# A change to a kernel

A Trainium2 kernel in Tile. Each change is traced through the code before it is run; then its result is given, and at the end why.

## The inputs

From the reference program:

~~~python
kernel_name = 'mk_sandwich_d1_jaxref_r4_d6f964'
~~~

The reference program's inputs, by name, type and shape:

~~~text
L0_attn_x: float32 [4, 1024, 256]
L0_attn_ln1_g: float32 [256]
L0_attn_ln1_b: float32 [256]
L0_attn_wq: float32 [256, 256]
L0_attn_wk: float32 [256, 256]
L0_attn_wv: float32 [256, 256]
L0_attn_wo: float32 [256, 256]
L0_attn_bo: float32 [256]
L0_attn_ln2_g: float32 [256]
L0_attn_ln2_b: float32 [256]
L0_attn_w_ff1: float32 [256, 1024]
L0_attn_b_ff1: float32 [1024]
L0_attn_w_ff2: float32 [1024, 256]
L0_attn_b_ff2: float32 [256]
L0_attn_w_d: float32 [256, 256]
L0_attn_b_d: float32 [256]
L0_ffn_norm_w: float32 [256]
L0_ffn_w1: float32 [1024, 256]
L0_ffn_w3: float32 [1024, 256]
L0_ffn_w2: float32 [256, 1024]
L0_ffn_gate_w: float32 [8, 256]
L0_ffn_a1: float32 [8, 16, 256]
L0_ffn_b1: float32 [8, 1024, 16]
L0_ffn_a3: float32 [8, 16, 256]
L0_ffn_b3: float32 [8, 1024, 16]
L0_ffn_a2: float32 [8, 16, 1024]
L0_ffn_b2: float32 [8, 256, 16]
~~~

## The kernel

This version passes the check below. Parts that the changes do not touch are left out, as marked.

~~~python
from contextlib import ExitStack
import concourse.bass as bass
import concourse.tile as tile
from concourse import mybir
from concourse.masks import make_identity, make_upper_triangular
from concourse._compat import with_exitstack
F32 = mybir.dt.float32
U32 = mybir.dt.uint32
I32 = mybir.dt.int32
AF = mybir.ActivationFunctionType
ALU = mybir.AluOpType
AX = mybir.AxisListType
P = 128
D = 256
DC = D // P
HEADS, DH = 4, 64
FF = 1024
FC = FF // P
E, R = 8, 16
SCALING = 2.0
DX = D + E
QK_SCALE = DH ** -0.25
NB, NTOK = 4, 1024
TB = 4
HT = TB // 2
BLK = TB * P
BPB = NTOK // BLK
NBLK = NB * BPB
GROUPS = ((0, 1), (5, 7), (2, 4), (3, 6))
CHIP = [e for g in GROUPS for e in g]
STRIP = E * R // len(GROUPS)
HALF = P // 2
CLASSES = ((0, 2), (0, 3), (1, 2), (1, 3), (0, 1), (2, 3))
SHARE = 80
WARM = 16
CODE = (0.0, 1.0, 3.0, 7.0)
KINDS = [CODE[a] + CODE[b] for a, b in (*CLASSES, (0, 0), (2, 2), (1, 1), (3, 3))]
NK = len(KINDS)
NQ = len(CLASSES) + 2
HB = BLK // 2
FIRST = [BLK * (1 + c) for c in range(len(CLASSES))] + [0, HB]
BEHIND = [r + BLK for r in FIRST[:-2]] + [HB, BLK]
REST = BLK * (1 + len(CLASSES))
ROWS = REST + NBLK * BLK + P
RW = 263
R_LO, R_HI, R_W, R_ID, R_SC, R_SH, R_LM = range(D, D + 7)
ORDER = (("H", 0, 5, None), *(("F", FIRST[c], 7, g) for c, g in enumerate(CLASSES)),
         ("G", REST, 7, None))
V_LN1G, V_LN1B, V_LN2G, V_LN2B, V_BFF2, V_NORM, V_BFF1 = 0, 2, 4, 6, 8, 10, 12
@with_exitstack
def sandwich_kernel(
    ctx: ExitStack,
    tc: tile.TileContext,
    x: bass.AP,
    vecs: bass.AP,
    wqv: bass.AP,
    wk: bass.AP,
    wo: bass.AP,
    bo: bass.AP,
    wff1: bass.AP,
    wff2: bass.AP,
    wd: bass.AP,
    bd: bass.AP,
    a13: bass.AP,
    gate: bass.AP,
    w1: bass.AP,
    w3: bass.AP,
    b1: bass.AP,
    b3: bass.AP,
    a2: bass.AP,
    w2: bass.AP,
    b2: bass.AP,
    out: bass.AP,
):
    nc = tc.nc
    PSUM = bass.MemoryType.PSUM
    wp = ctx.enter_context(tc.tile_pool(name="wp", bufs=1))
    sm = ctx.enter_context(tc.tile_pool(name="sm", bufs=2))
    xp = ctx.enter_context(tc.tile_pool(name="xp", bufs=2))
    zp = ctx.enter_context(tc.tile_pool(name="zp", bufs=2))
    sp = ctx.enter_context(tc.tile_pool(name="sp", bufs=2))
    bp = ctx.enter_context(tc.tile_pool(name="bp", bufs=1))
    x1p = ctx.enter_context(tc.tile_pool(name="x1p", bufs=2))
    gp = ctx.enter_context(tc.tile_pool(name="gp", bufs=4))
    qp = ctx.enter_context(tc.tile_pool(name="qp", bufs=2))
    mp1 = ctx.enter_context(tc.tile_pool(name="mp1", bufs=1))
    mp2 = ctx.enter_context(tc.tile_pool(name="mp2", bufs=2))
    ps = ctx.enter_context(tc.tile_pool(name="ps", bufs=2, space=PSUM))
    phh = ctx.enter_context(tc.tile_pool(name="phh", bufs=1, space=PSUM))
    pyy = ctx.enter_context(tc.tile_pool(name="pyy", bufs=1, space=PSUM))
    dr = ctx.enter_context(tc.tile_pool(name="dr", bufs=1, space=bass.MemoryType.DRAM))
    rows = dr.tile([ROWS, RW], F32, tag="rows", name="rows")
    kept = dr.tile([NBLK * BLK, RW], F32, tag="kept", name="kept")
    lines = dr.tile([NBLK + 1, 3, BLK], F32, tag="lines", name="lines")
    ident = wp.tile([P, P], F32, tag="ident", name="ident")
    make_identity(nc, ident)
    ones = wp.tile([P, P], F32, tag="ones", name="ones")
    nc.gpsimd.memset(ones, 1.0)
    neghalf = wp.tile([P, 2 * TB], F32, tag="neghalf", name="neghalf")
    nc.gpsimd.memset(neghalf, -0.5)
    eidx = mp2.tile([P, E, R], F32, tag="m0", name="eidx")
    for e in range(E):
        nc.gpsimd.memset(eidx[:, e, :], float(e))
    eidx_f = eidx.rearrange("p e r -> p (e r)")
    before = wp.tile([P, P], F32, tag="before", name="before")
    make_upper_triangular(nc, before, 1.0, diag=False)
    floors = wp.tile([P, TB, 2, 3], F32, tag="floors", name="floors")
    steps = wp.tile([P, TB, 2, 3], F32, tag="steps", name="steps")
    for g in range(3):
        nc.gpsimd.memset(floors[:, :, :, g], float(2 * g + 2))
        nc.gpsimd.memset(steps[:, :, :, g], CODE[g + 1] - CODE[g])
    kinds = wp.tile([P, TB, NK], F32, tag="kinds", name="kinds")
    for c in range(NK):
        nc.gpsimd.memset(kinds[:, :, c], KINDS[c])
    behind = wp.tile([P, TB, NQ], F32, tag="behind", name="behind")
    starts = wp.tile([P, TB, 2], F32, tag="starts", name="starts")
    for c in range(NQ):
        nc.gpsimd.memset(behind[:, :, c], float(BEHIND[c]))
    for c in range(2):
        nc.gpsimd.memset(starts[:, :, c], float(FIRST[4 + c]))
    count = sm.tile([P, TB + 1, NK], F32, tag="count", name="count")
    for c in range(NK):
        nc.gpsimd.memset(count[:, 0, c : c + 1], float(
            FIRST[c] if c < 4 else FIRST[c] - SHARE if c < 6
            else FIRST[c] - FIRST[c - 2] + SHARE if c < 8 else 0))
    short = wp.tile([P, NQ], F32, tag="short", name="short")
    nc.gpsimd.memset(short, 0.0)
    flank = wp.tile([P, 2], F32, tag="flank", name="flank")
    for k in range(4):
        for c in range(2):
            nc.gpsimd.memset(flank[k * STRIP : (k + 1) * STRIP, c : c + 1],
                             ((-1.0, 1.0), (1.0, 0.0))[k % 2][c])
    cbds = []
    for c in range(DC):
        t = wp.tile([P, P], F32, tag=f"cbd{c}", name=f"cbd{c}")
        nc.gpsimd.memset(t, 0.0)
        cbds.append(t)
    xts, zs = {}, {}
    def tokens(ap, i):
        return ap[i * BLK : (i + 1) * BLK, :].rearrange("(p t) d -> p t d", t=TB)
    def load_z(i):
        if i in (2, 3):
            zs[i] = sp.tile([P, TB, RW], F32, tag="row", name=f"z_{i}")[:, :, 0:D]
        else:
            zs[i] = zp.tile([P, TB, D], F32, tag="z", name=f"z_{i}")
        if i > 1:
            nc.sync.dma_start(out=zs[i], in_=tokens(x, i))
            return
        for t, eng in ((0, nc.sync), (HT, nc.scalar)):
            eng.dma_start(out=zs[i][:, t : t + HT, :], in_=tokens(x, i)[:, t : t + HT, :])
    def load_w(eng, src, shape, name, pattern=None, **kw):
        t = wp.tile(shape, F32, tag=name, name=name)
        eng.dma_start(out=t, in_=src.rearrange(pattern, **kw) if pattern else src)
        return t
    def load_ranks(src, name):
        t = wp.tile([P, src.shape[-1]], F32, tag=name, name=name)
        for e in range(E):
            to = CHIP.index(e) * R
            nc.sync.dma_start(out=t[to : to + R, :], in_=src[e * R : (e + 1) * R, :])
        return t
    load_z(0)
    vec = load_w(nc.sync, vecs, [P, 20], "vec")
    wqv_c = wqv.rearrange("(c p) f -> p c f", p=P)
    wq_raw = mp2.tile([P, DC, D], F32, tag="m1", name="wq_raw")
    nc.sync.dma_start(out=wq_raw, in_=wqv_c[:, :, 0:D])
    gate_s = load_w(nc.scalar, gate, [P, DC, E], "gate_s", "(c p) f -> p c f", p=P)
    wk_s = load_w(nc.scalar, wk, [P, DC, D], "wk_s", "(c p) f -> p c f", p=P)
    load_z(1)
    wv_s = wp.tile([P, DC, D], F32, tag="wv_s", name="wv_s")
    nc.scalar.dma_start(out=wv_s, in_=wqv_c[:, :, D : 2 * D])
    wo_s = load_w(nc.scalar, wo, [P, DC, D], "wo_s", "(c p) f -> p c f", p=P)
    bo_s = load_w(nc.scalar, bo.partition_broadcast(P), [P, D], "bo_s")
    wff2_s = mp1.tile([P, FC, D], F32, tag="actA", name="wff2_s")
    nc.sync.dma_start(out=wff2_s, in_=wff2.rearrange("(c p) f -> p c f", p=P))
    wd_s = wp.tile([P, DC, DX], F32, tag="wd_s", name="wd_s")
    nc.sync.dma_start(out=wd_s[:, :, 0:D], in_=wd.rearrange("(c p) f -> p c f", p=P))
    bd_s = wp.tile([P, DX], F32, tag="bd_s", name="bd_s")
    nc.sync.dma_start(out=bd_s[:, 0:D], in_=bd.partition_broadcast(P))
    load_z(2)
    wff1_s = load_w(nc.sync, wff1, [P, DC, FF], "wff1_s", "(c p) f -> p c f", p=P)
    load_z(3)
    w1_s = load_w(nc.sync, w1, [P, DC, FF], "w1_s", "(c p) f -> p c f", p=P)
    b1_s = load_ranks(b1, "b1_s")
    w3_s = load_w(nc.sync, w3, [P, DC, FF], "w3_s", "(c p) f -> p c f", p=P)
    b3_s = load_ranks(b3, "b3_s")
    w2_s = load_w(nc.sync, w2, [P, FC, D], "w2_s", "(c p) f -> p c f", p=P)
    b2_s = load_ranks(b2, "b2_s")
    held = []
    free = {"V": 0.0, "A": 0.0, "G": 0.0}
    pe, idle = [0.0], [0.0]
    homes = [(ps, "ps"), (ps, "ps"), (pyy, "py0"), (pyy, "py1"),
             *((phh, f"ph{k}{a}") for k in range(2) for a in range(2))]
    slots, last = [0.0] * len(homes), [0]
    def now():
        return pe[0] / 2400.0 + idle[0]
    def plan(engine, cost, after):
        free[engine] = max(free[engine], now(), after) + cost
        return free[engine] + 0.35
    def V(cost, after=0.0, locks=0):
        at = max(free["V"], now(), after)
        held[:] = [h for h in held if h[1] > now()]
        for begin, end in held:
            if locks and begin < at < end:
                after = at = end
                locks -= 1
        return plan("V", cost, after)
    table = ["exp"]
    def A(cost, after=0.0, of=None):
        if of and of != table[0]:
            table[0] = of
            cost += 1.3
        return plan("A", cost, after)
    def G(cost, after=0.0, holds=True):
        end = plan("G", cost, after)
        if holds:
            held.append((free["G"] - cost, free["G"]))
        return end
    later, at_end = [], {}
    def defer(key, after, cost, do):
        later.append((key, after, cost, do))
    def catch_up(key=None, soon=None, by=None):
        while later:
            if soon is not None and max(free["G"], later[0][1]) > soon:
                break
            if by is not None and max(free["G"], now(), later[0][1]) + later[0][2] > by + 0.3:
                break
            if key is not None and key not in [k for k, *_ in later]:
                break
            what, after, cost, do = later.pop(0)
            do()
            at_end[what] = G(cost, after)
    def calm():
        return free["V"] - 0.5
    def psum(name):
        last[0] = slots.index(min(slots))
        slots[last[0]] = 1e9
        pool, tag = homes[last[0]]
        return pool.tile([P, BLK], F32, tag=tag, name=name)
    def read_out(end, slot=None):
        slots[last[0] if slot is None else slot] = end
        return end
    def blk(shape, tag, name):
        return bp.tile(shape, F32, tag=tag, name=name)
    def small(shape, tag, name, bufs=None):
        return sm.tile(shape, F32, tag=tag, name=name, **({"bufs": bufs} if bufs else {}))
    def mm(out_, lhsT, rhs, start, stop, **kw):
        k, m = lhsT.shape[0], lhsT.shape[-1]
        part = "rows" if k < P else "columns" if m in (HALF, STRIP) else "all"
        pe[0] += 4 * max(rhs.shape[-1], 150) * (k if k < P else m if part != "all" else P) // P
        turn(part)
        nc.tensor.matmul(out_, lhsT=lhsT, rhs=rhs, start=start, stop=stop, **kw)
    array = ["all"]
    def turn(part):
        if part != array[0]:
            pe[0] += 900 if (array[0], part) == ("rows", "all") else 420
            array[0] = part
    def flip(out_, in_):
        turn("all")
        pe[0] += 2 * P
        nc.tensor.transpose(out_, in_, ident)
    def vcol(v, c):
        return vec[:, v + c : v + c + 1]
    def tiles(name, n=TB):
        return (small([P, n, 6], "st", f"st_{name}", 8),
                small([P, n, 2], f"mv{name[:2]}", f"mv_{name}", 6))
    def stats(t, st, mv, js, after=0.0, o=0):
        for j in js:
            nc.vector.bn_stats(out=st[:, j - o, :], in_=t[:, j, 0:D])
            nc.vector.bn_aggr(out=mv[:, j - o, :], in_=st[:, j - o, :])
            end = V(0.57, after)
        return end
    def rsqrt(mv, eps, name, after=0.0):
        n = mv.shape[1]
        a = small([P, n], "rsa", f"rsa_{name}", 8)
        r = small([P, n], "rs", f"rs_{name}", 8)
        nc.vector.tensor_scalar(a, mv[:, :, 1], eps, None, ALU.add)
        e = V(0.2, after, 1)
        catch_up(by=e)
        nc.gpsimd.tensor_tensor(r, a, neghalf[:, 0:n], ALU.pow)
        return a, r, G(1.1 if n == TB else 0.8, e)
    def rsqrt2(mv, eps, eps2, r, name, after=0.0):
        n = mv.shape[1]
        a = small([P, n], "r2a", f"r2a_{name}", 6)
        nc.vector.tensor_scalar(a, mv[:, :, 1], 1 + eps2, eps * eps2, ALU.mult, ALU.add)
        e = V(0.2, after, 1)
        catch_up(by=e)
        nc.gpsimd.tensor_tensor(r, a, neghalf[:, 0:n], ALU.pow)
        return G(1.1 if n == TB else 0.8, e)
    def less_mean(mv, r, name):
        m = small([P, mv.shape[1]], "lm", f"lm_{name}", 8)
        nc.vector.scalar_tensor_tensor(m, mv[:, :, 0], -1.0, r, ALU.mult, ALU.mult)
        return m, V(0.3, 0.0, 1)
    def normalize(dst, src, mv, r, lm, lm_end, who, o=0):
        ends = []
        for k, w in enumerate(who):
            j = o + k
            if w == "V":
                nc.vector.tensor_scalar(
                    dst[:, j, :], src[:, j, 0:D], mv[:, k, 0:1], r[:, k : k + 1],
# ... lines 300 to 309 left out
    def transposed(src, name, evacuate):
        for c in range(DC):
            pt = psum(f"pt_{name}_{c}")
            for j in range(TB):
                flip(pt[:, j * P : (j + 1) * P], src[:, j, c * P : (c + 1) * P])
            evacuate(c, pt)
            end = read_out(A(0.7, now() + 0.2))
            yield end if c == DC - 1 else 0.0
    wq_s = wp.tile([P, DC, DX], F32, tag="wq_s", name="wq_s")
    bq_s = wp.tile([P, DX], F32, tag="bq_s", name="bq_s")
    nc.gpsimd.memset(bq_s[:, D:DX], 0.0)
    wff2d_s = wp.tile([P, FC, DX], F32, tag="wff2d", name="wff2d")
    bff1_s = wp.tile([P, FC], F32, tag="bff1", name="bff1")
    def centred(dst, w, cols, name, cost):
        n = dst[0].shape[-1]
        pw = psum(name)
        for c in range(DC):
            mm(pw[:, 0:n], ones, w[:, c, cols], c == 0, c == DC - 1)
        for c in range(DC):
            nc.vector.scalar_tensor_tensor(
                dst[c], pw[:, 0:n], -1.0 / D, w[:, c, cols], ALU.mult, ALU.add
            )
            e = V(cost, now() + 0.2)
        return read_out(e)
    ARRIVE = {"z0": 3.3, "z1": 9.1, "wqv": 8.6, "wff2": 14.6, "z2": 15.0, "wff1": 18.0, "z3": 19.0, "x": 48.0}
# ... lines 335 to 346 left out
                wq_s[:, :, D + 2 * g : D + 2 * g + 2], gate_s[:, :, a : b + 1 : b - a]
            )
            V(0.1)
        yield lambda: 0 in heads
        pb = psum("pbq")
        for c in range(DC):
            mm(pb[:, 0:D], vcol(V_LN1B, c).to_broadcast([P, P]), wq_raw[:, c, :], c == 0, c == DC - 1)
        nc.vector.tensor_copy(bq_s[:, 0:D], pb[:, 0:D])
        read_out(V(0.4, now() + 0.2))
        nc.scalar.activation(wk_s[:, 0, :], wk_s[:, 0, :], AF.Copy, scale=vcol(V_LN1G, 0))
        A(0.45)
        nc.scalar.activation(wk_s[:, 1, :], wk_s[:, 1, :], AF.Copy, scale=vcol(V_LN1G, 1))
        A(0.45)
        yield 0.0
    def prepare_attn():
        yield ARRIVE["wqv"] + 1.0
        yield lambda: 0 in heads
        bv = small([P, DC], "bv", "bv", 1)
        pv = psum("pv")
        for v in range(DC):
            for c in range(DC):
                mm(pv[:, v : v + 1], wv_s[:, c, v * P : (v + 1) * P], vcol(V_LN1B, c),
                   c == 0, c == DC - 1)
        nc.vector.tensor_copy(bv, pv[:, 0:DC])
        yield read_out(V(0.15, now() + 0.2))
        pw = psum("pw")
        for v in range(DC):
            mm(pw[:, 0:D], bv[:, v : v + 1].to_broadcast([P, P]), wo_s[:, v, :], v == 0, v == DC - 1)
        nc.vector.tensor_tensor(bo_s, bo_s, pw[:, 0:D], ALU.add)
        nc.vector.tensor_scalar(bo_s, bo_s, 1.0 / HEADS, None, ALU.mult)
        read_out(V(0.8, now() + 0.2))
        for c in range(DC):
            nc.vector.tensor_scalar(wv_s[:, c, :], wv_s[:, c, :], vcol(V_LN1G, c), None, ALU.mult)
            V(0.41)
        yield 0.0
    a13_s = wp.tile([P, DC, 2 * P], F32, tag="a13_s", name="a13_s")
    a2_s = wp.tile([P, FC, P], F32, tag="a2_s", name="a2_s")
    eid = wp.tile([P, 1], F32, tag="eid", name="eid")
    eids = wp.tile([P, len(CLASSES)], F32, tag="eids", name="eids")
    def prepare_ranks():
        yield lambda: once.done and 1 in flipped
        pe_ = psum("peid")
        flip(pe_[:, 0:P], eidx_f)
        nc.vector.tensor_copy(eid, pe_[:, 0:1])
        read_out(V(0.15, now() + 0.2))
        for k, g in enumerate(CLASSES):
            for j in range(4):
                nc.gpsimd.memset(eids[j * STRIP : (j + 1) * STRIP, k : k + 1],
                                 2.0 * (g[j % 2] - j))
            G(0.3)
        nc.gpsimd.tensor_scalar(eids, eids, eid[:, 0:1], None, ALU.add)
        G(0.3)
        raw = mp1.tile([P, DC, 2 * P], F32, tag="actB", name="a13_raw")
        raw2 = mp1.tile([P, FC, P], F32, tag="actA", name="a2_raw")
        nc.sync.dma_start(out=raw, in_=a13.rearrange("(c p) f -> p c f", p=P))
        nc.sync.dma_start(out=raw2, in_=a2.rearrange("(c p) f -> p c f", p=P))
        yield now() + 8.0
        for t, r_, n in ((a13_s.rearrange("p c (a k) -> p (c a) k", a=2),
                          raw.rearrange("p c (a k) -> p (c a) k", a=2), 2 * DC), (a2_s, raw2, FC)):
            for g, (a, b) in enumerate(GROUPS):
                nc.scalar.copy(
                    t[:, :, g * STRIP : (g + 1) * STRIP].rearrange("p n (i r) -> p n i r", r=R),
                    r_.rearrange("p n (e r) -> p n e r", r=R)[:, :, a : b + 1 : b - a, :],
                )
                A(0.25 + n * STRIP / 1000.0)
            yield 0.0
    folded, sums_of = [], []
    def weight_sums():
        f = max(len(sums_of) - 1, 0)
        if not sums_of:
            pw = psum("pbf")
            sums_of.append((pw, last[0]))
        pw = sums_of[0][0]
        for c in range(DC):
            mm(pw[:, 2 * f : 2 * f + 2], wff1_s[:, c, f * P : (f + 1) * P],
               vec[:, V_LN2G + c : V_LN2B + c + 1 : V_LN2B - V_LN2G], c == 0, c == DC - 1)
        sums_of.append(f)
    def prepare_ff():
        yield ARRIVE["wff2"]
        wff2T = mp1.tile([P, DC, FF], F32, tag="actB", name="wff2T")
        for c in range(DC):
            for h in range(2):
                pt = psum(f"pwt_{c}_{h}")
                for j in range(4):
                    flip(pt[:, j * P : (j + 1) * P], wff2_s[:, h * 4 + j, c * P : (c + 1) * P])
                nc.scalar.copy(wff2T[:, c, h * BLK : (h + 1) * BLK], pt)
                e = read_out(A(0.6, now() + 0.2))
                yield 0.0
        wdT = mp2.tile([P, DC, D], F32, tag="m1", name="wdT")
        bdT = mp2.tile([P, D], F32, tag="wt", name="bdT")
        pt = psum("pwdt")
        for e_ in range(DC):
            for c in range(DC):
                flip(pt[:, e_ * D + c * P : e_ * D + (c + 1) * P], wd_s[:, c, e_ * P : (e_ + 1) * P])
        nc.scalar.copy(wdT.rearrange("p e d -> p (e d)"), pt)
        read_out(A(0.6, now() + 0.2))
        pt = psum("pbdt")
        for c in range(DC):
            flip(pt[:, c * P : (c + 1) * P], bd_s[:, c * P : (c + 1) * P])
        nc.scalar.copy(bdT, pt[:, 0:D])
        e = read_out(A(0.45, now() + 0.2))
        yield e
        pw = psum("pwdg")
        for e_ in range(DC):
            g = wq_s[:, e_, D:DX]
            for c in range(DC):
                mm(pw[:, c * E : (c + 1) * E], wdT[:, e_, c * P : (c + 1) * P], g,
                   e_ == 0 and c == 0, False, skip_group_check=True)
            mm(pw[:, DC * E : (DC + 1) * E], bdT[:, e_ * P : (e_ + 1) * P], g, False, e_ == DC - 1,
               skip_group_check=True)
        nc.vector.tensor_copy(
            wd_s[:, :, D:DX], pw[:, 0 : DC * E].rearrange("p (c e) -> p c e", e=E)
        )
        nc.vector.tensor_copy(bd_s[:, D:DX], pw[:, DC * E : (DC + 1) * E])
        yield read_out(V(0.25, now() + 0.2))
        for f in range(FC):
            pw = psum(f"pwd_{f}")
            for c in range(DC):
                mm(pw[:, 0:DX], wff2T[:, c, f * P : (f + 1) * P], wd_s[:, c, :], c == 0, c == DC - 1)
            nc.vector.tensor_copy(wff2d_s[:, f, :], pw[:, 0:DX])
            read_out(V(0.4, now() + 0.2))
            yield 0.0
        folded.append(True)
        pw = psum("pbd")
        for c in range(DC):
            mm(pw[:, 0:DX], vcol(V_BFF2, c).to_broadcast([P, P]), wd_s[:, c, :], c == 0, c == DC - 1)
        nc.vector.tensor_tensor(bd_s, bd_s, pw[:, 0:DX], ALU.add)
        read_out(V(0.4, now() + 0.2))
        yield 0.0
        yield lambda: len(sums_of) > FC
        pw, slot = sums_of[0]
        sums = pw[:, 0 : 2 * FC].rearrange("p (f k) -> p f k", k=2)
        less = small([P, FC], "lessff", "lessff", 1)
        nc.vector.tensor_scalar(less, sums[:, :, 0], -1.0 / D, None, ALU.mult)
        nc.vector.tensor_tensor(bff1_s, vec[:, V_BFF1 : V_BFF1 + FC], sums[:, :, 1], ALU.add)
        yield read_out(V(0.3, now() + 0.2), slot)
        for h in range(2):
            cols = slice(h * BLK, (h + 1) * BLK)
            pc = psum(f"pc1_{h}")
            for j in range(4):
                k = 4 * h + j
                flip(pc[:, j * P : (j + 1) * P], less[:, k : k + 1].to_broadcast([P, P]))
            for c in range(DC):
                nc.vector.scalar_tensor_tensor(
                    wff1_s[:, c, cols], wff1_s[:, c, cols], vcol(V_LN2G, c), pc, ALU.mult, ALU.add
                )
                e = V(0.69, now() + 0.2)
            read_out(e)
            yield 0.0
    rrs, qTs, norms, mixes, kmaxes, ksums, kzs, xgs = {}, {}, {}, {}, {}, {}, {}, {}
    keyed, summed, attended, stored = set(), set(), set(), {}
    zeds, heads = {}, set()
    def prelude(i):
        if i not in zs:
            load_z(i)
        z = zs[i]
        yield now() + 2.5 if i > 3 else ARRIVE[f"z{i}"]
        st, mv = tiles(f"in{i}")
        for js in ((0, 1), (2, 3)):
            yield lambda: i < 2 or free["V"] < now() + 0.5
            stats(z, st, mv, js)
        rr = rrs[i] = small([P, TB], "rr", f"rr_x{i}", 3)
        if 0 < i < 4:
            lm = small([P, TB], "lm", f"lm_z{i}", 8)
            nc.vector.tensor_scalar(lm, mv[:, :, 0], -1.0, None, ALU.mult)
            V(0.15)
            rsqrt2(mv, 1e-5, 1e-5, rr, f"x{i}")
            nc.gpsimd.tensor_tensor(lm, lm, rr, ALU.mult)
            e = G(0.5)
            norms[i] = mv
            yield lambda: 0 in heads if i == 1 else now() > e and free["A"] < now() + 1.5
            zeds[i] = normalize(z, z, mv, rr, lm, e, "AAAA")
        else:
            yield rsqrt2(mv, 1e-5, 1e-5, rr, f"x{i}")
            norms[i] = mv
            yield lambda: i < 4 or i - 2 in summed
            lm, e = less_mean(mv, rr, f"z{i}")
            zeds[i] = normalize(z, z, mv, rr, lm, e, "VAVA")
    def front(i):
        b, h = divmod(i, BPB)
        def new(what, shape):
            pool, tag = {
                1: {"hT": (bp, "h2T"), "q": (mp1, "copy"), "k0": (gp, "g"), "k1": (gp, "g")},
                0: {},
            }.get(i if i < 2 else 3 if i == 2 else i % 2 * 3, {
                "hT": (mp2, "u0"), "q": (mp2, "tT"), "k0": (mp2, "act0"), "k1": (mp2, "act1"),
            }).get(what, (bp, what))
            return pool.tile(shape, F32, tag=tag, name=f"{what}_{i}")
        yield lambda: i in zeds
        z = zs[i]
        yield zeds[i]
        hT = new("hT", [P, DC, BLK])
        def to_h(c, pt):
            nc.scalar.copy(hT[:, c, :], pt)
        for he in transposed(z, f"h{i}", to_h):
            yield 0.0
        heads.add(i)
        yield he
        yield lambda: zeroth.done
        q = new("q", [P, TB, DX])
        qsum = small([P, TB, HEADS], "qsum", f"qsum_{i}")
        q16 = q[:, :, 0:D].rearrange("p t (h d) -> p t h d", h=HEADS)
        for jj in range(0, TB, 2):
            for j in (jj, jj + 1):
                pq = psum(f"pq_{i}_{j}")
                for c in range(DC):
                    mm(pq[:, 0:DX], hT[:, c, j * P : (j + 1) * P], wq_s[:, c, :], c == 0, c == DC - 1)
                nc.vector.tensor_tensor(q[:, j, :], pq[:, 0:DX], bq_s, ALU.add)
                read_out(V(0.42, now() + 0.2))
                if i in (2, 3):
                    weight_sums()
                if j == jj:
                    yield 0.0
            qmax = small([P, 2, HEADS], "qmax", f"qmax_{i}_{jj}", 3)
            qs = q16[:, jj : jj + 2]
            nc.vector.tensor_reduce(qmax, qs, AX.X, ALU.max)
            nc.vector.tensor_tensor(
                qs, qs, qmax.unsqueeze(3).to_broadcast([P, 2, HEADS, DH]), ALU.subtract
            )
            qe = V(1.35)
            nc.scalar.activation(q[:, jj : jj + 2, 0:D], q[:, jj : jj + 2, 0:D], AF.Exp, scale=QK_SCALE)
            qe = A(0.6, qe, "exp")
            yield 0.0
        wide = small([P, TB], "wide", f"wide_{i}")
        nc.vector.reciprocal(wide, rrs[i])
        yield lambda: i < 6 or 2 * i - 11 in turned
        xgs[i] = small([P, TB, E], "xg", f"xg_{i}", 6)
        nc.vector.tensor_tensor(
            xgs[i], q[:, :, D:DX], wide.unsqueeze(2).to_broadcast([P, TB, E]), ALU.mult
        )
        V(0.3, 0.0, 1)
        if h == 0:
            kmaxes[b] = small([P, DC, BPB], "kmax", f"kmax_{b}", 3)
        kmax = kmaxes[b]
        ks = []
        for c in range(DC):
            k = new(f"k{c}", [P, BLK])
            ks.append(k)
            pk = psum(f"pk_{i}_{c}")
            for cc in range(DC):
                mm(pk, wk_s[:, cc, c * P : (c + 1) * P], hT[:, cc, :], cc == 0, cc == DC - 1)
            nc.vector.tensor_reduce(kmax[:, c, h : h + 1], pk, AX.X, ALU.max)
            nc.scalar.copy(k, pk)
            read_out(max(V(0.7, now() + 0.2), A(0.6, now() + 0.2)))
            if c == DC - 1:
                keyed.add(i)
            yield 0.0
        yield lambda: h == 0 or b in ksums
        kbias = small([P, DC], "kbias", f"kbias_{i}", 4)
        if h == 0:
            nc.vector.tensor_scalar(kbias, kmax[:, :, 0], -QK_SCALE, None, ALU.mult)
        else:
            nc.vector.tensor_reduce(kbias, kmax, AX.X, ALU.max)
            nc.vector.tensor_scalar(kbias, kbias, -QK_SCALE, None, ALU.mult)
        kb = V(0.3)
        ksum = small([P, DC], "ksum", f"ksum_{i}", 4)
        for c in range(DC):
            nc.scalar.activation(
                ks[c], ks[c], AF.Exp, bias=kbias[:, c : c + 1], scale=QK_SCALE,
                accum_out=ksum[:, c : c + 1],
            )
            ke = A(0.7, kb, "exp")
        if h == 0:
            ksums[b] = (kbias, ksum)
        else:
            kbias0, ksum0 = ksums[b]
            less = small([P, DC], "less", f"less_{b}")
            nc.vector.tensor_tensor(less, kbias, kbias0, ALU.subtract)
            nc.scalar.activation(less, less, AF.Exp)
            e = A(0.2, V(0.15), "exp")
            yield max(e, ke)
            nc.vector.tensor_tensor(ksum0, ksum0, less, ALU.mult)
            nc.vector.tensor_tensor(ksum, ksum, ksum0, ALU.add)
            nc.vector.reciprocal(ksum, ksum)
            V(0.4, max(e, ke))
        yield max(qe, calm())
        nc.vector.tensor_reduce(qsum, q16, AX.X, ALU.add)
        nc.vector.reciprocal(qsum, qsum)
        nc.vector.tensor_tensor(
            q16, q16, qsum.unsqueeze(3).to_broadcast([P, TB, HEADS, DH]), ALU.mult
        )
        yield V(2.6, 0.0, 1)
        yield lambda: i < 2 or i - 2 in attended
        qT = qp.tile([P, DC, BLK], F32, tag="qT", name=f"qT_{i}")
        qTs[i] = qT
        def to_q(c, pt):
            nc.scalar.copy(qT[:, c, :], pt)
        for _ in transposed(q, f"q{i}", to_q):
            yield 0.0
        yield lambda: i != 3 or 2 in summed
        kt = new("q", [P, TB, D])
        for jj in range(0, TB, 2):
            pt = psum(f"pkt_{i}_{jj}")
            for j in (jj, jj + 1):
                for c in range(DC):
                    flip(pt[:, (j - jj) * D + c * P : (j - jj) * D + (c + 1) * P],
                         ks[c][:, j * P : (j + 1) * P])
            nc.scalar.copy(kt[:, jj : jj + 2, :].rearrange("p t d -> p (t d)"), pt)
            end = read_out(A(0.6, now() + 0.2))
            yield 0.0
        yield end
        yield lambda: i == 0 or i - 1 in summed
        pz = psum(f"pz_{i}")
        for c in range(DC):
            for n in range(TB):
                mm(pz[:, c * D : (c + 1) * D], kt[:, n, c * P : (c + 1) * P], z[:, n, :],
                   n == 0, n == TB - 1)
        if h == 0:
            kz = mp1.tile([P, DC, D], F32, tag="kz", name=f"kz_{b}")
            kzs[b] = kz
            nc.vector.tensor_copy(kz.rearrange("p c d -> p (c d)"), pz)
# ... lines 658 to 668 left out
        zk = mix = mp1.tile([P, DC, D], F32, tag="mix", name=f"mix_{b}")
# ... lines 670 to 700 left out
    def prefill(k):
        if k == 0:
            none.append(mp2.tile([P, BLK], F32, tag="m0", name="none"))
            nc.gpsimd.memset(none[0], float(NBLK * BLK))
            G(0.6)
        m = NBLK * BLK // 4
        nc.sync.dma_start(
            out=rows[k * m : (k + 1) * m, :].rearrange("(p n) d -> p n d", p=P),
            in_=none[0][:, 0:RW].unsqueeze(1).to_broadcast([P, m // P, RW]),
        )
    SPARE = (2, 3, 6)
    AFTER = {4: 0, 5: 1, 6: 2, 7: 4}
    fed, turned, flipped, tails = set(), set(), set(), []
    def middle(i):
        pool, tag = (sp, "row") if i in SPARE else (xp, "x")
        xt = xts[i] = pool.tile([P, TB, RW], F32, tag=tag, name=f"x_{i}")
# ... lines 717 to 721 left out
        x1 = pool.tile([P, TB, D], F32, tag=tag, name=f"x1_{i}", bufs=1)
# ... lines 723 to 747 left out
        _, r, re = rsqrt(mv, 1e-5, f"x1_{i}", e)
        aside = {1: "u0", 3: "act", 5: "act"}.get(i)
        yield lambda: aside != "u0" or 2 in keyed and 3 in summed
        yield lambda: i < 2 or (i - 2 if i < 7 else i - 1) in fed
        yield lambda: aside != "act" or ranked.done
        if aside == "act":
            both = mp1.tile([P, 2 * DC, BLK], F32, tag="actA", name=f"x1T_{i}")
            x1T, h2T = both[:, 0:DC, :], both[:, DC : 2 * DC, :]
        else:
            (pool, tag), (pool2, tag2) = (
                ((mp2, "u0"), (mp2, "tT")) if i == 1 else ((mp1, "copy"), (bp, "h2T"))
            )
            x1T = pool.tile([P, DC, BLK], F32, tag=tag, name=f"x1T_{i}")
            h2T = pool2.tile([P, DC, BLK], F32, tag=tag2, name=f"h2T_{i}")
        def to_x1(c, pt):
            nc.scalar.copy(x1T[:, c, :], pt)
# ... lines 764 to 775 left out
        W = BLK // 2
        for hf in range(2):
            ts = slice(hf * W, (hf + 1) * W)
            gs = []
            if aside == "act":
                four = mp1.tile([P, FC // 2, BLK], F32, tag="actB", name=f"g_{i}_{hf}")
            for fp in range(FC // 2):
# ... lines 783 to 785 left out
                else:
                    pool, tag = (mp2, ("yacc", "wt")[fp % 2]) if i == 1 else (gp, "g")
                    g = pool.tile([P, BLK], F32, tag=tag, name=f"g_{i}_{hf}_{fp}")
                gs.append(g)
# ... lines 790 to 807 left out
            y = x1p.tile([P, HT, DX], F32, tag="y", name=f"y_{i}_{hf}")
# ... lines 809 to 829 left out
    def in_halves(rank, starts):
        both = small([P, rank.shape[1], 2], f"both{rank.shape[1]}", "both", 1)
        nc.vector.tensor_tensor(both, rank[:, :, 4:6], starts, ALU.min)
        nc.vector.tensor_tensor(rank[:, :, 6:8], rank[:, :, 6:8], rank[:, :, 8:10], ALU.add)
        nc.vector.tensor_tensor(rank[:, :, 6:8], rank[:, :, 6:8], both, ALU.add)
        V(0.3, 0.0, 3)
    gates = [0]
    def behind_gates():
        seen, late = gates[0], now() + 9.0
        yield lambda: gates[0] > seen or now() > late
    def tail(i, hf, y, mv, e):
# ... lines 841 to 875 left out
        at = sm.tile([P, TB, 8], U32, tag="at", name=f"at_{i}")
# ... lines 877 to 897 left out
        def weights():
            atf = small([P, TB, 2], "atf", f"atf_{i}")
            nc.vector.tensor_copy(atf, at[:, :, 0:2])
            e0, e1 = atf[:, :, 0], atf[:, :, 1]
            nc.vector.tensor_tensor(xt[:, :, R_LO], e0, e1, ALU.min)
            nc.vector.tensor_tensor(xt[:, :, R_HI], e0, e1, ALU.max)
            sg = small([P, TB], "sg", f"sg_{i}")
            nc.vector.tensor_tensor(sg, e1, e0, ALU.is_gt)
            nc.vector.scalar_tensor_tensor(sg, sg, 0.5, th, ALU.subtract, ALU.mult)
            nc.vector.tensor_scalar(xt[:, :, R_W], sg, 0.5, None, ALU.add)
            return V(1.2, d, 5)
        last = i == NBLK - 1
        yield e
        if last:
# ... lines 912 to 942 left out
        of = rank[:, :, 0:NQ]
# ... lines 944 to 952 left out
        to = sm.tile([P, TB], I32, tag="to", name=f"to_{i}")
# ... lines 954 to 959 left out
        catch_up(by=e)
# ... lines 961 to 964 left out
        routed[i] = G(4.4, e, False) + 3.0
        if i in (ORDER[0][2], NBLK - 1):
            if last:
                yield from behind_gates()
            cs = slice(NQ - 2 if i < NBLK - 1 else 0, NQ)
            have = small([P, 1, NK], "have", f"have_{i}", 1)
            nc.vector.tensor_copy(have, counts[i + 1][:, 0:1, :])
# ... lines 972 to 976 left out
    def normed(dst, row, end, js=range(TB)):
        ends = []
        for j in js:
            sc, sh = row[:, j, R_SC : R_SC + 1], row[:, j, R_SH : R_SH + 1]
            if j % 2 == 0:
                nc.vector.tensor_scalar(dst[:, j, :], row[:, j, 0:D], sc, sh, ALU.mult, ALU.add)
                ends.append(V(0.41, end, 1))
            else:
                nc.scalar.activation(dst[:, j, :], row[:, j, 0:D], AF.Identity, bias=sh, scale=sc)
                ends.append(A(0.6, end))
        return max(ends)
    def scatter(dst, at, src, last_row, group):
        ins = nc.gpsimd.indirect_dma_start(
            out=dst[:, :], out_offset=bass.IndirectOffsetOnAxis(ap=at, axis=0), in_=src,
            in_offset=None, bounds_check=last_row, oob_is_err=False,
        ).ins
        if group in groups:
            tc.declare_no_dep(ins, group=group, reason="no two of these rows are the same")
        groups.add(group)
        tc.add_to_no_dep_group(group, ins)
# ... lines 997 to 999 left out
    def banks(k, name):
        return [phh.tile([P, BLK], F32, tag=f"ph{k}{a}", name=f"{name}_{a}") for a in range(2)]
    def prepare(n, kind, src, pair_of=None):
        row = sp.tile([P, TB, RW], F32, tag="row", name=f"row_{n}")
        line = lines[NBLK if n == "all" else n]
        at = 0
        for w, ap in src:
# ... lines 1007 to 1012 left out
        u0 = mp2.tile([P, 2, BLK], F32, tag="u0", name=f"u0_{n}")
        t = u0.rearrange("p a n -> p (a n)").rearrange("p (t d) -> p t d", d=D)
        whose = small([P, 3, TB], "whose", f"whose_{n}")
        nc.vector.tensor_copy(whose, row[:, :, R_LO : R_W + 1].rearrange("p t c -> p c t"))
        we = V(0.2, 0.0, 1)
        te = normed(t, row, 0.0)
        to = sm.tile([P, TB], I32, tag="back", name=f"back_{n}")
        nc.vector.tensor_scalar(to, row[:, :, R_ID], 0.0, float(NBLK * BLK), ALU.max, ALU.min)
        V(0.15)
        yield we
        pm = psum(f"pm_{n}")
        flip(pm[0 : 3 * TB, 0:P], whose.rearrange("p c t -> p (c t)"))
        m0 = mp2.tile([P, BLK], F32, tag="m0", name=f"m0_{n}")
        m1 = mp2.tile([P, BLK], F32, tag="m1", name=f"m1_{n}")
        wt = mp2.tile([P, BLK], F32, tag="wt", name=f"wt_{n}")
# ... lines 1028 to 1031 left out
        def spread(dst, what, cols=slice(0, BLK)):
            nc.sync.dma_start(out=dst, in_=line[what, cols].partition_broadcast(dst.shape[0]))
        if kind == "F":
# ... lines 1035 to 1037 left out
            bw = zp.tile([P, FF], F32, tag="z", name=f"bw_{n}")
            two = gp.tile([P, BLK], F32, tag="g", name=f"aw_{n}")
# ... lines 1040 to 1061 left out
        tT = mp2.tile([P, DC, BLK], F32, tag="tT", name=f"tT_{n}")
        def to_t(c, pt):
            nc.scalar.activation(tT[:, c, :], pt, AF.Copy, scale=vcol(V_NORM, c))
        yield from transposed(t, f"s{n}", to_t)
        mine = eids[:, CLASSES.index(pair_of) :] if kind == "F" else eid
# ... lines 1067 to 1074 left out
        else:
            dm = mp2.tile([P, BLK], F32, tag="yacc", name=f"dm_{n}")
# ... lines 1077 to 1083 left out
        yield at_end[key] - 1.5
        us = [u0]
        if kind == "F":
            pu = psum(f"pu_{n}")
            for c in range(DC):
                mm(pu, aw[:, c, :], tT[:, c, :], c == 0, c == DC - 1)
            nc.vector.tensor_tensor(u0[:, 0, :], pu, m0, ALU.mult)
            e = read_out(V(0.69, now() + 0.2))
            us += [bw, b2w]
        elif kind == "H":
            pu = psum(f"pu_{n}")
            for a in range(2):
                for c in range(DC):
                    for h in range(2):
                        r = slice(h * HALF, (h + 1) * HALF)
                        mm(pu[r, a * 256 : (a + 1) * 256],
                           a13_s[:, c, a * P + h * HALF : a * P + (h + 1) * HALF],
                           tT[:, c, h * 256 : (h + 1) * 256], a == 0 and c == 0,
                           a == 1 and c == DC - 1, skip_group_check=True)
            for k, m in enumerate((m0, dm)):
                nc.vector.tensor_tensor(
                    u0[:, k, :].rearrange("p (a n) -> p a n", a=2),
                    pu.rearrange("p (a n) -> p a n", a=2),
                    m[:, 0:HB].unsqueeze(1).to_broadcast([P, 2, HB]), ALU.mult,
# ... lines 1108 to 1110 left out
        else:
            us.append(mp1.tile([P, 2, BLK], F32, tag="copy", name=f"u1_{n}"))
            for a in range(2):
                pu = psum(f"pu_{n}_{a}")
                for c in range(DC):
                    mm(pu, a13_s[:, c, a * P : (a + 1) * P], tT[:, c, :], c == 0, c == DC - 1)
                nc.vector.tensor_tensor(us[a][:, 0, :], pu, m0, ALU.mult)
                nc.vector.tensor_tensor(us[a][:, 1, :], pu, dm, ALU.mult)
                e = read_out(V(1.38, now() + 0.2))
                yield 0.0
        moe[n] = (row, to, tT, m0, m1, wt, us, e)
    W13 = ((w1_s, b1_s), (w3_s, b3_s))
    def experts(n, kind):
        row, to, tT, m0, m1, wt, us, ready = moe[n]
        low, high = slice(0, HALF), slice(HALF, P)
        strips = [slice(k * STRIP, (k + 1) * STRIP) for k in range(4)]
        def new(tag, name):
            return mp2.tile([P, BLK], F32, tag=tag, name=f"{name}_{n}")
        def base(f, ph, b, cs=range(DC)):
            fs = slice(f * P, (f + 1) * P)
            for a in range(2) if kind == "H" else (b,):
                for c in cs:
                    if kind == "H":
                        mm(ph[b][:, a * HB : (a + 1) * HB], W13[a][0][:, c, fs],
                           tT[:, c, b * HB : (b + 1) * HB], a == 0 and c == 0, False,
                           skip_group_check=True)
                    else:
                        mm(ph[b], W13[a][0][:, c, fs], tT[:, c, :], c == 0,
                           kind == "F" and c == DC - 1)
        def silu(to, h, after, cost=0.6):
            if len(fed) < NBLK:
                nc.scalar.activation(to, h, AF.Tanh, scale=0.5)
                e = A(cost, after)
                nc.vector.scalar_tensor_tensor(to, to, 1.0, h, ALU.add, ALU.mult)
                return V(cost + 0.09, e)
            nc.scalar.activation(to, h, AF.Silu)
            return A(cost, after, "silu")
        def gated(to, h3, halved, after, cost=0.69):
            gates[0] += 1
            if halved:
                nc.vector.scalar_tensor_tensor(to, to, 0.5, h3, ALU.mult, ALU.mult)
            else:
                nc.vector.tensor_tensor(to, to, h3, ALU.mult)
            return V(cost, after)
        def swiglu(h1, h3, th, after, cost=0.69):
            e = silu(th, h1, after, cost - 0.09)
            return gated(th, h3, len(fed) < NBLK, e, cost)
        def inner(f, k, ph):
            fs = slice(f * P, (f + 1) * P)
# ... lines 1160 to 1174 left out
        def down(f, acts):
            if kind == "G":
                for k in range(2):
                    mm(py[k], a2_s[:, f, :], acts[k], f == 0, f == FC - 1)
                return
            for k in range(2):
                for h, r in enumerate((low, high)):
                    mm(py[0][r, k * HB : (k + 1) * HB], a2_s[:, f, r],
                       acts[k][:, h * HB : (h + 1) * HB], f == 0 and k == 0,
                       f == FC - 1 and k == 1, skip_group_check=True)
        def mixed(f, acts, e):
            ac = halves[f // 4][:, f % 4, :]
            for k, (x0, x1, op) in enumerate((
                (acts[1], acts[0], ALU.subtract), (ac, wt, ALU.mult), (ac, acts[0], ALU.add)
            )):
                if final and f == FC - 1:
                    nc.vector.tensor_tensor(ac, x0, x1, op)
                    at_end[n, f, k] = V(0.69)
                    continue
                defer((n, f, k), e, 1.28,
                      lambda x0=x0, x1=x1, op=op: nc.gpsimd.tensor_tensor(ac, x0, x1, op))
        def halved(f, ph, turned):
# ... lines 1197 to 1207 left out
            for k, act, bank in both:
                e[k] = gated(act, bank[1], len(fed) < NBLK, e[k])
            return acts, e, read
        def down_two(f, four):
            pa = psum(f"pya_{n}_{f}")
            for k in range(4):
                g = ORDER[n][3][k % 2]
                mm(pa[strips[k], :], a2_s[:, f + k // 2, strips[g]], four[k // 2][k % 2], True, True)
            if f == 0:
                nc.vector.tensor_copy(yacc, pa)
            else:
                nc.vector.tensor_tensor(yacc, yacc, pa, ALU.add)
            return read_out(V(0.69, now() + 0.2))
        o = tT.rearrange("p c n -> p (c n)").rearrange("p (t d) -> p t d", d=D)
        po, ym, halves = None, None, {}
        final = n == len(ORDER) - 1
        def share(j):
            return po[j // 2][:, j % 2 * D : (j % 2 + 1) * D]
        def up(j, f):
            mm(share(j), halves[f // 4][:, f % 4, j * P : (j + 1) * P], w2_s[:, f, :],
               j % 2 == 0 and f == 0, False, skip_group_check=True)
# ... lines 1229 to 1243 left out
        def end(jj, m):
# ... lines 1245 to 1284 left out
            def store(j):
                if m == TB:
                    nc.gpsimd.tensor_tensor(o[:, j, :], o[:, j, :], row[:, j, 0:D], ALU.add)
                scatter(out, to[:, j : j + 1], o[:, j, :], NBLK * BLK - 1, "out")
                if j == TB - 1:
                    ended.add(n)
# ... lines 1291 to 1319 left out
        def taken():
            nonlocal py
            py = [pyy.tile([P, BLK], F32, tag=f"py{a}", name=f"py_{n}_{a}") for a in range(2)]
        def value_tiles(k):
            t = ("actA", "actB")[k]
            halves[k] = mp1.tile([P, FC // 2, BLK], F32, tag=t, name=f"{t}_{n}")
        def whole_base(f):
            if f:
                pair[0] = 1 - pair[0]
            ph = banks(pair[0], f"ph_{n}_{f}")
            for a in range(2):
                base(f, ph, a)
            return ph
# ... lines 1333 to 1383 left out
        py, fixed = None, False
        if kind == "F":
# ... lines 1386 to 1391 left out
            yacc = mp2.tile([P, BLK], F32, tag="yacc", name=f"yacc_{n}")
            e, e1, free_at = 0.0, 0.0, [0.0, 0.0]
            pend, begun = [], None
            for f in range(FC):
# ... lines 1396 to 1413 left out
                if f and f % 2 == 0:
                    yield max(made, e - 1.4)
                    down_two(f - 2, pend)
                    pend = []
                elif alone and f < FC - 1:
                    yield max(free_at[1 - mine], e - 1.2)
                    begun = banks(1 - mine, f"ph_{n}_{f + 1}")
# ... lines 1421 to 1457 left out
    class Stream:
        def __init__(self, may, *gs):
            self.steps = (h for g in gs for h in g())
            self.may = may
            self.ready, self.done, self.long = 0.0, False, False
        def can(self, banks=True):
            if self.done or not self.may() or banks and min(slots) > now() + 0.2:
                return False
            self.may = always
            return self.ready <= now()
        def step(self):
            h = next(self.steps, None)
            self.long = isinstance(h, tuple)
            if self.long:
                h = h[0]
            if h is None:
                self.done = True
            elif callable(h):
                self.may = h
            else:
                self.ready = h
    def always():
        return True
    EN = mybir.EngineType
    with tc.manual_schedule(engines={EN.PE, EN.DVE, EN.Activation, EN.Pool}):
# ... lines 1483 to 1486 left out
        preludes = [
            Stream(lambda i=i: i < 4 or i - 2 in summed, lambda i=i: prelude(i))
            for i in range(NBLK)
        ]
        fronts = [Stream(always, lambda i=i: front(i)) for i in range(NBLK)]
        zeroth = Stream(always, prepare_q)
        first = Stream(always, prepare_attn)
        once = Stream(always, prepare_ff)
        ranked = Stream(always, prepare_ranks)
        blocks = [
            Stream(lambda i=i: i < 2 or (stored.get(AFTER[i]) == 2 if i in AFTER else i - 2 in attended and i in summed),
                   lambda i=i: middle(i))
            for i in range(NBLK)
        ]
        ready = [
# ... lines 1502 to 1507 left out
        def blocks_rows(kind, at):
            w = HB if kind == "H" else BLK
            return [(w, rows[a : a + w, :]) for a in (at, at + HB)[: BLK // w]]
        def sides():
            yield from closing
            yield from preludes
            yield zeroth
            yield from ready
            yield from tails
            yield from fronts
            yield from blocks
            yield first
            yield once
            yield ranked
        def side():
            catch_up(soon=now() + 0.2)
            can = [s for s in sides() if s.can()]
            return min(can, key=lambda s: s.long, default=None)
        def filler():
            return next((s for s in finals if s.can(False)), None)
        def wait(main=None):
            at = [s.ready for s in [*sides(), *finals, *([main] if main else [])]
                  if not s.done]
            at += [min(slots) - 0.2, *routed.values()]
            at += [max(free["G"], later[0][1])] if later else []
            idle[0] += max(min((t for t in at if t > now()), default=now()) - now(), 0.05)
        for n, (kind, *_) in enumerate(ORDER):
# ... lines 1535 to 1542 left out
            while not main.done:
                s = side()
                if s:
                    s.step()
                elif main.can(False):
                    main.step()
                elif filler():
                    filler().step()
                else:
                    wait(main)
        while not all(f.done for f in finals):
# ... lines 1554 to 1562 left out
    flag = sm.tile([P, 1], F32, tag="flag", name="flag")
    nc.vector.tensor_reduce(flag, short, AX.X, ALU.max)
    flag_i = sm.tile([P, 1], I32, tag="flag_i", name="flag_i")
    nc.vector.tensor_copy(flag_i, flag)
    lacking = nc.values_load(flag_i[0:1, 0:1], min_val=0, max_val=1)
    with tc.If(lacking > 0):
        with tc.For_i(0, NBLK, 1) as i:
            groups.clear()
            closing.clear()
# ... lines 1572 to 1582 left out
_VECS = ["attn_ln1_g", "attn_ln1_b", "attn_ln2_g", "attn_ln2_b", "attn_b_ff2", "ffn_norm_w", "attn_b_ff1"]
def kernel(**inputs):
# ... lines 1585 to 1614 left out
    for name, a in laid.items():
        a = _np.ascontiguousarray(a)
        arrays[f"in_{name}_dram"] = a
        args.append(nc.dram_tensor(f"in_{name}_dram", a.shape, _mybir.dt.from_np(a.dtype), kind="ExternalInput").ap())
    args.append(nc.dram_tensor("out_0_dram", (NB * NTOK, D), F32, kind="ExternalOutput").ap())
# ... lines 1620 to 1624 left out
~~~

## The check

Each version is built for the chip and then run in the instruction-level simulator with its race detector on. The run must end, and the outputs must be finite and agree with the reference within bounds. A version can fail by a data race, a semaphore race, a deadlock, NaN or inf, wrong values, a read of memory that it has not written, or a refusal by the build. The simulator fills memory that was never written with NaN and refuses most reads of bytes that still belong to an earlier tile. Tile gives a tile its slot at its first write; tiles of one tag take their slots in the order in which the code first writes them, while other ready work may be reordered; a deadlock over slots is found when the kernel is built.

## Change 1, to the kernel above

~~~diff
--- before.py
+++ after.py
@@ -141,6 +141,8 @@
     def load_z(i):
         if i in (2, 3):
             zs[i] = sp.tile([P, TB, RW], F32, tag="row", name=f"z_{i}")[:, :, 0:D]
+        elif i == NBLK - 1:
+            zs[i] = mp2.tile([P, TB, D], F32, tag="tT", name=f"z_{i}")
         else:
             zs[i] = zp.tile([P, TB, D], F32, tag="z", name=f"z_{i}")
         if i > 1:
@@ -499,6 +501,8 @@
     def prelude(i):
         if i not in zs:
             load_z(i)
+        if i == NBLK - 2:
+            load_z(i + 1)
         z = zs[i]
         yield now() + 2.5 if i > 3 else ARRIVE[f"z{i}"]
         st, mv = tiles(f"in{i}")
~~~

### Trace

1. Hunk 1 (`load_z`): for `i == NBLK - 1` = 7, `z_7` moves from pool `zp`, tag "z" to pool `mp2` (bufs=2), tag "tT", shape [P, TB, D]. Hunk 2 (`prelude`): at `i == NBLK - 2` = 6, `load_z(7)` is called right after `load_z(6)`. It touches tags "z" and "tT" and the sync DMA queue. `prelude(7)` then finds 7 in `zs` and does not load.

2. Constants and space. NB=4, BPB=1024/512=2, NBLK=8, so the indices are 7 and 6. "tT" already holds `tT` [P, DC, BLK] = 1024 fp32 and `q` [P, TB, DX] = 4*264 = 1056 fp32. `z_7` is 4*256 = 1024 fp32, so the slot does not grow. No space refusal.

3. Is every byte of `z_7` written before it is read? `i > 1` takes `nc.sync.dma_start(out=zs[i], in_=tokens(x, i))`, which covers [P, TB, D] in full. `bn_stats` reads `t[:, j, 0:D]`, and `normalize` works in place. `tokens(x, 7)` ends at row 4096, in bounds. `prelude(7)` yields `now() + 2.5` only as a cost estimate; the data dependence is Tile's. Closed by the DMA line.

4. Tag "z": does `z_6` still find a slot? `z_4`, `z_5`, `z_6` rotate through two slots. `prelude(6)` is gated by `i - 2 in summed`, so 4 has been summed and `pz_4` has been emitted. Dropping `z_7` only eases this tag.

5. Who else takes "tT"? `front`'s `new` maps i=2 and odd i >= 3 to "q": (mp2, "tT"), used twice per front: `q` and later `kt = new("q", [P, TB, D])`. `middle(1)` takes `h2T_1` from "tT" through `((mp2, "u0"), (mp2, "tT")) if i == 1`. `prepare(n)` takes `tT_n`. In sequence: q_2, q_3, their kt, `h2T_1`, q_5, kt_5, q_7, kt_7, tT_n, with two slots.

6. Lifetime of `z_7`: from `prelude(6)` (4 in summed) to `mm(pz..., z[:, n, :], ...)` in front(7), at least. Before that read come `yield lambda: i < 6 or 2 * i - 11 in turned` (3 in turned for i=7) and `i - 1 in summed` (6 summed). Front(6) itself needs 1 in turned. So one of the two slots is taken for a long stretch that includes fronts 5, 6 and 7.

7. Does front(7) alone fit? `z_7` holds one slot, `q_7` the other. `q_7` is last read by `transposed(q, ...)`, emitted before the first `kt_7` copy, so `kt_7` takes the slot of `q_7` from the free pool. Fits.

8. Does front(5) fit beside `h2T_1`? `middle(1)` waits for `2 in keyed and 3 in summed`, then writes `h2T_1`, which must live until its feed-forward products are done (those lines are partly left out). Without the change, `h2T_1` plus one of q_5 / kt_5 made exactly two. With `z_7`, three are wanted.

9. Middle trip, first order: `h2T_1`, q_5, `z_7`, kt_5. `z_7` waits for the flips of q_5; the kt_5 write, `nc.scalar.copy(kt[...], pt)`, then needs the slot of `h2T_1`. Second order: `h2T_1`, `z_7`, q_5: the DVE add into q_5 needs that slot. Third: `z_7`, q_5, `h2T_1`, kt_5: the same for kt_5.

10. Does any gate make front(5) wait for `middle(1)`? For i=5 the printed gates are `zeds`, `zeroth.done`, `i < 6` true, `b in ksums`, 3 in attended, `i != 3` true and 4 in summed. None names fed or turned 1. `sides()` yields `fronts` before `blocks`, so ready front(5) steps go ahead of middle(1). Middle(1)'s products cost about 16*4*512/2400 = 13.7 µs for the first layer plus about 32*4*264/2400 = 14 µs for the second, filling gaps after 3 is summed and behind middle(0).

11. What if the waiting write is emitted before middle(1)'s last `h2T_1` matmuls? `manual_schedule` covers PE, DVE, Activation and Pool, so their order is as emitted. The Trainium skill says the ScalarE and VectorE queues are strict FIFO. An ACT copy or DVE add that waits for the slot holds everything behind it. The later `h2T_1` products need PSUM banks emptied by activations behind that write, so the release never comes. Freeing `z_7` instead needs front(7), which is later still. This is a cycle over slots.

12. `prepare(0)` needs block 5 routed, after block 3 is fed, so `tT_0` probably comes after `pz_7`; no further trouble seen. Races: Tile orders the new accesses.

13. Weighing: space, shapes and data are sound. The fault is a third live tile in a two-slot tag across fronts 5 to 7, with no gate against `h2T_1`. Whether middle(1) happens to finish first depends on planned times and unseen lines, but front priority makes overlap likely. The forecast is a deadlock found at the build.

Verdict before the run: it deadlocks (chance of passing: 30 in 100).

### Result

The version deadlocked.

~~~text
DeadlockException: Deadlock detected!
Tile x_6_2676 (needed by I-2677, InstDMACopy from kernel.py::721) is waiting for a slot of tag 'row' of pool 'sp' (bufs=2); all of that tag's slots are held by x_2_1024, x_3_1127.
Tile bw_1_4261 (needed by I-4263, InstDMACopy from kernel.py::1048) is waiting for a slot of tag 'z' of pool 'zp' (bufs=2); all of that tag's slots are held by z_5_1091, z_6_1498.
Tile q_5_1690 (needed by I-1696, InstTensorCopy from kernel.py::648) is waiting for a slot of tag 'tT' of pool 'mp2' (bufs=2); all of that tag's slots are held by h2T_1_1094, z_7_1500.
Tile x_5_2365 (needed by I-2366, InstDMACopy from kernel.py::721) is waiting for a slot of tag 'x' of pool 'xp' (bufs=2); all of that tag's slots are held by x_1_277, x_4_1797.
If the tiles on a line above must be live at the same time, raise bufs= for their tag or give some of them another tag.
  line 1624, in kernel: with _tile.TileContext(nc) as tc:
~~~

## Trying a fix

Steps 8 and 9 found this: h2T_1_1094 and z_7_1500 hold both slots of tag 'tT' (bufs=2), and q_5_1690 is kt_5, named q_5 by `new`, whose copy I-1696 at line 648 waits. The load of z_7 must wait for block 1's products.

~~~diff
--- before.py
+++ after.py
@@ -500,8 +500,7 @@
     zeds, heads = {}, set()
     def prelude(i):
+        yield lambda: i < NBLK - 1 or i in zs
         if i not in zs:
             load_z(i)
-        if i == NBLK - 2:
-            load_z(i + 1)
         z = zs[i]
         yield now() + 2.5 if i > 3 else ARRIVE[f"z{i}"]
@@ -527,4 +526,7 @@
             lm, e = less_mean(mv, rr, f"z{i}")
             zeds[i] = normalize(z, z, mv, rr, lm, e, "VAVA")
+            if i == NBLK - 2:
+                yield lambda: 1 in fed
+                load_z(i + 1)
     def front(i):
         b, h = divmod(i, BPB)
~~~

The load stays in prelude(6) and in 'tT', but is emitted only once block 1 is fed, so h2T_1 likely needs no further product and its slot can serve z_7 while q_5 and kt_5 share the other. Middle(1) names no gate on block 6 or 7, so the wait should end. The risks are the left-out place where `fed` grows, and a later front(7) whose z_7 and q_7 could meet tT_0. Both look smaller than the fault closed. Chance of passing: 72 in 100.

The patched version passed the check.

The run confirms that the gated load builds and passes in the simulator; not run on a chip. The patch cures the fault. It gives up the load at the start of `prelude(6)`, and `prelude(7)` waits for it. "The load of z_7 must wait" is too strong: another tag could also serve. That `fed` marks `h2T_1`'s last product guesses at left-out lines. Neither hunk was tested alone.

## Why change 1 failed

A tile waits at its first write until a slot of its tag is free, and with the order fixed by `manual_schedule` the release must not be emitted behind that wait on the same engine, nor need work that is. The rule comes from the message and the code. `z_7` cannot go before front(7), which needs 6 summed, hence 5 summed, hence `kt_5`. The message shows `h2T_1` still held at the `kt_5` copy; its last reads are in left-out lines, so that they stand behind that copy is read from the deadlock, not from the code. Before the change `z_7` was on `zp` "z", which left "tT" for `h2T_1` plus one of `q_5`/`kt_5`.

On a chip. The build stops while the instructions are being ordered, so no program exists and nothing reaches a chip.

The trace in hindsight. The forecast was right. Steps 8 and 9 decided it, and they hold. The message fits the first order in step 9; its third order is less likely, since the number of `h2T_1` comes well before that of `z_7`, though the slots go by first writes. The products in step 10 recount to 13.7 and 14.1 µs, though the loops behind them are partly left out. Step 11's PSUM argument and step 12's placing of `tT_0` rest on unseen lines. The result settles step 13's doubt: `h2T_1` was still held at the `kt_5` copy. The patched version kept `z_7` on "tT" and passed with a gate on block 1, which fits that account.

To carry over. When a prefetched tile moves to a shared tag, list every tile of that tag that is live at any time between its first write and its last read, including one written earlier and still in use, as `h2T_1` was, and a name requested twice in one stage. Count those live together against `bufs`; where they exceed it, check that the release of one of them does not stand behind the write that waits.
